# A change to a kernel

A Trainium2 kernel in raw Bass. Each change is traced through the code before it is run; then its result is given, and at the end why.

## The inputs

From the reference program:

~~~python
kernel_name = 'mk_xattn_ffn_d2_seqx_r8_2cc354'
~~~

The reference program's inputs, by name, type and shape:

~~~text
x: float32 [2, 512, 128]
ctx_1024: float32 [2, 77, 128]
L0_xattn_Wq: float32 [128, 128]
L0_xattn_bq: float32 [128]
L0_xattn_Wk: float32 [128, 128]
L0_xattn_bk: float32 [128]
L0_xattn_Wv: float32 [128, 128]
L0_xattn_bv: float32 [128]
L0_xattn_scale: float32 [1, 1, 128]
L0_ffn_Wr: float32 [8, 128]
L0_ffn_W1: float32 [8, 512, 128]
L0_ffn_W2: float32 [8, 128, 256]
L1_xattn_Wq: float32 [128, 128]
L1_xattn_Wkv: float32 [128, 256]
L1_ffn_W1: float32 [512, 128]
L1_ffn_b1: float32 [512]
L1_ffn_W2: float32 [128, 512]
L1_ffn_b2: float32 [128]
~~~

## The kernel

This version passes the check below. Parts that the changes do not touch are left out, as marked.

~~~python
import concourse.bass as bass
from concourse import mybir
from contextlib import ExitStack
import numpy as np
P = 128
B, N_TOK, C = 2, 512, 128
CTX = 77
HEADS = 16
HEAD_DIM = C // HEADS
EXPERTS, FFN = 8, 256
TILES = N_TOK // P
CHUNKS_PER_EXPERT = FFN // P
CHUNKS = EXPERTS * CHUNKS_PER_EXPERT
FF1 = 4 * C
FF1_CHUNKS = FF1 // P
# ... lines 16 to 19 left out
LN_EPS = 1e-5
# ... lines 21 to 29 left out
def build(nc, x, pack, rows, w1, w2, ternary_w, out):
# ... lines 31 to 33 left out
    with ctx:
        def sb(name, shape, dt=f32):
            return ctx.enter_context(nc.sbuf_tensor(name, shape, dt))
        def sem(name):
            return ctx.enter_context(nc.semaphore(name))
        def bank(name):
            return ctx.enter_context(nc.psum_tensor(name, [P, 512], f32))
        def per_half(name, shape, dt=f32):
            return [sb(f"{name}_{h}", shape, dt) for h in range(B)]
# ... lines 43 to 47 left out
        x_in = per_half("x_in", [P, TILES, C])
        def packed(name):
            a, b = PACK[name]
            return small[:, a:b]
        ctxT, ident = packed("ctxT"), packed("ident")
# ... lines 53 to 73 left out
        bq_inv_sp = sb("bq_inv_sp", [P, 1])
# ... lines 75 to 88 left out
        v1 = sb("v1", [CTX, B, C])
        LN = range(8)
        ln_stats = [sb(f"ln_stats_{i}", [P, TILES, 6]) for i in LN]
# ... lines 92 to 104 stand in the diff
        q_inv_eps = per_half("q_inv_eps", [P, TILES])
        den = per_half("den", [P, TILES, HEADS])
# ... lines 107 to 113 stand in the diff
        top8_at = per_half("top8_at", [P, TILES, 8], u32)
        gap = per_half("gap", [P, TILES])
        gap_tanh = per_half("gap_tanh", [P, TILES])
# ... lines 117 to 121 left out
        routeT = per_half("routeT", [2 * EXPERTS, N_TOK], f32r)
        moeT = [sb("moeT", [P, N_TOK])] * B
        x2 = per_half("x2", [P, TILES, C])
# ... lines 125 to 147 stand in the diff
        acc_ps = bank("acc_ps")
# ... lines 149 to 154 stand in the diff
        w1_in = [sem(f"w1_in_{e}") for e in range(EXPERTS)]
        w2_in = [sem(f"w2_in_{e}") for e in range(EXPERTS)]
        ones_set, powers_set, v_ones_set = sem("ones_set"), sem("powers_set"), sem("v_ones_set")
        scale_row_ps, scale_read = sem("scale_row_ps"), sem("scale_read")
# ... lines 159 to 165 left out
        k1T_ps_ready, k1T_ready = sem("k1T_ps_ready"), sem("k1T_ready")
        wqk_ps_ready, wqk_ready = sem("wqk_ps_ready"), sem("wqk_ready")
        v1_ps_ready, v1_ready = sem("v1_ps_ready"), sem("v1_ready")
# ... lines 169 to 198 stand in the diff
            sem("ff_ps_ready"), sem("gelu_ready"), sem("gelu_hi_ready"), sem("gelu_lo_ready"))
        y_ps_ready, y_ready, y_stored = sem("y_ps_ready"), sem("y_ready"), sem("y_stored")
        dve_chain, act_chain, pool_chain = sem("dve_chain"), sem("act_chain"), sem("pool_chain")
        def ln_index(layer, h, which):
            return 4 * layer + 2 * h + which
        block = ctx.enter_context(nc.Block())
        @block.sync
        def _(sp_q):
# ... lines 207 to 219 stand in the diff
                sp_q.wait_ge(y_ready, h + 1)
                sp_q.dma_start(out[:, h, :], yT[h][:, :]).then_inc(y_stored, 16)
            sp_q.wait_ge(y_stored, 16 * B)
        @block.gpsimd
        def _(pool):
            nc.gpsimd.memset(ones[:, :], 1.0).then_inc(ones_set, 1)
            nc.gpsimd.memset(half_power[:, :], 0.5).then_inc(powers_set, 1)
            nc.gpsimd.memset(neg_half_power[:, :], -0.5).then_inc(powers_set, 1)
# ... lines 228 to 236 stand in the diff
                                        ALU.pow).then_inc(k_factor_ready, 1)
            def q_root(h):
# ... lines 239 to 241 left out
            def w_lo(e):
                pool.wait_ge(w_hi_ready, 2 * e + 2)
                nc.gpsimd.tensor_tensor(w1_lo[:, e, :], w1_raw[:, e % RAW, :], w1_hi[:, e, :].bitcast(f32),
                                        ALU.subtract).then_inc(w_lo_ready, 1)
# ... lines 246 to 282 stand in the diff
                act.wait_ge(w1_in[e], 16)
                nc.scalar.activation(w1_hi[:, e, :], w1_raw[:, e % RAW, :], ACT.Copy).then_inc(w_hi_ready, 1)
                act.wait_ge(w2_in[e], 16)
                nc.scalar.activation(w2_hi[:, e, :, :], w2_raw[:, e % RAW, :, :], ACT.Copy).then_inc(w_hi_ready, 1)
# ... lines 287 to 313 left out
            def abs_sums():
                act.wait_ge(tw_in, 16)
                for i in range(2):
                    if i:
                        act.wait_ge(abs_ready, i)
# ... lines 319 to 330 stand in the diff
                nc.scalar.activation(q_sq[h][:, :], q_act[h][:, :], ACT.Square).then_inc(q_sq_ready, 1)
# ... lines 332 to 352 stand in the diff
                if n >= HL:
                    act.wait_ge(w2_done, n - HL + 1)
                nc.scalar.activation(hid_hi[n % HL][:, :], hid[n % AB][:, :], ACT.Copy).then_inc(hid_hi_ready, 1)
            def read_acc(h):
                act.wait_ge(acc_ready, h + 1)
                nc.scalar.activation(moeT[h][:, :], acc_ps[:, :], ACT.Copy).then_inc(moeT_ready, 1)
            def softmax_exp(h):
                act.wait_ge(s_shift_ready, h + 1)
                nc.scalar.activation(s_exp[h][:, :, :], s_shift[h][:, :, :], ACT.Exp,
                                     scale=float(1.0 / np.sqrt(C))).then_inc(s_exp_ready, 1)
            def read_probsT(h):
                act.wait_ge(probsT_ps_ready, h + 1)
                nc.scalar.activation(probsT[h][:, :], side1[0:CTX, :], ACT.Copy).then_inc(probsT_ready, 1)
            def ff_gelu(h, c):
                k = FF1_CHUNKS * h + c
                act.wait_ge(ff_ps_ready, k + 1)
                if h:
                    act.wait_ge(gelu_lo_ready, k - FF1_CHUNKS + 1)
# ... lines 371 to 451 stand in the diff
            links = [0]
# ... lines 453 to 456 left out
            def ln_begin(src, i):
                for t in range(TILES):
                    last = nc.vector.bn_stats(ln_stats[i][:, t, :], src[:, t, :])
                link(last)
# ... lines 461 to 473 stand in the diff
                                                    op0=ALU.max, op1=ALU.add))
# ... lines 475 to 504 left out
            def select_round():
                nc.vector.tensor_tensor(select[:, :, :],
                                        ident[0:2 * EXPERTS, 0:EXPERTS].unsqueeze(2).broadcast_to([2 * EXPERTS, EXPERTS, P]),
                                        ident[0:2 * EXPERTS, EXPERTS:2 * EXPERTS].unsqueeze(2).broadcast_to([2 * EXPERTS, EXPERTS, P]),
                                        ALU.add).then_inc(select_ready, 1)
            def q_second(h):
                dve.wait_ge(q_relu_ready, h + 1)
                nc.vector.tensor_scalar(q_act[h][:, :], q_relu[h][:, :], eps_inv_sp[:, :], None, ALU.add).then_inc(q_act_ready, 1)
            def q_third(h):
                dve.wait_ge(q_sq_ready, h + 1)
                nc.vector.tensor_tensor(q_cube[h][:, :], q_sq[h][:, :], q_act[h][:, :], ALU.mult).then_inc(q_cube_ready, 1)
            def att0_begin(h):
                dve.wait_ge(att0_ps_ready, h + 1)
                link(nc.vector.reciprocal(q_rec[h][:, :], side0[:, 0:TILES]))
                nc.vector.tensor_tensor(q_ratio[h][:, :], side0[:, TILES:2 * TILES], q_rec[h][:, :],
                                        ALU.mult).then_inc(q_ratio_ready, 1)
            def att0_end(h):
# ... lines 522 to 530 left out
                for i, ps in enumerate((side0[:, P:P + 2 * KV_COLS], side1[:, 0:2 * KV_COLS])):
                    nd = ps.rearrange("p (t c) -> p t c", t=2)[:, :, 0:C]
                    last = nc.vector.tensor_tensor(
# ... lines 534 to 536 left out
                        ALU.mult)
                last.then_inc(att0_read, 1)
                dve.wait_ge(att0_read, h + 1)
# ... lines 540 to 546 stand in the diff
                lg = side1[:, 0:TILES * EXPERTS].rearrange("p (t e) -> p t e", t=TILES)
# ... lines 548 to 554 left out
            def route_weights(h):
# ... lines 556 to 572 left out
                nc.vector.tensor_tensor(route_hl[h][:, :, EXPERTS:2 * EXPERTS], route[h][:, :, :],
                                        route_hl[h][:, :, 0:EXPERTS].bitcast(f32), ALU.subtract).then_inc(route_ready, 1)
            def route_T(h):
                dve.wait_ge(routeT_ps_ready, h + 1)
# ... lines 577 to 588 stand in the diff
                    dve.wait_ge(w2_done, n - HL + 1)
                nc.vector.tensor_tensor(hid_lo[n % HL][:, :], hid[n % AB][:, :], hid_hi[n % HL][:, :].bitcast(f32),
                                        ALU.subtract).then_inc(hid_lo_ready, 1)
# ... lines 592 to 596 left out
            def ternary(i):
# ... lines 598 to 600 left out
                nc.vector.scalar_tensor_tensor(out=tern[:, i, :], in0=tw_raw[:, i, :], scalar=t_hi[:, i:i + 1],
# ... lines 602 to 631 stand in the diff
                dve.wait_ge(gelu_hi_ready, k + 1)
                nc.vector.tensor_tensor(gelu_lo[c][:, :], gelu[c][:, :], gelu_hi[c][:, :].bitcast(f32),
# ... lines 634 to 713 stand in the diff
            xn4_rest(1)
            for c in range(FF1_CHUNKS):
                ff_rest(1, c)
# ... lines 717 to 726 stand in the diff
                nc.tensor.matmul(gate_ps[1][:, 0:C], ones[0:1, :], row_sb[:, 4 * C:5 * C],
# ... lines 728 to 746 left out
            def head_sums():
# ... lines 748 to 753 left out
                last.then_inc(kvh_ps_ready, 1)
# ... lines 755 to 766 stand in the diff
                pe.wait_ge(q_sq_ready, h + 1)
# ... lines 768 to 770 left out
                for t in range(TILES):
                    last = nc.tensor.matmul(side0[:, TILES + t:TILES + t + 1], q_six[h][:, t * P:(t + 1) * P], ones[:, 0:1],
# ... lines 773 to 783 stand in the diff
                pe.wait_ge(logits_read, h + 1)
# ... lines 785 to 788 left out
            def spread(g):
# ... lines 790 to 794 left out
                nc.tensor.matmul(spread_ps[:, :], select[:, e, :], routeT[h][:, :], start=True, stop=True).then_inc(spread_ready, 1)
# ... lines 796 to 821 stand in the diff
                e, c = divmod(j, CHUNKS_PER_EXPERT)
# ... lines 823 to 827 left out
                hi, lo = hid_hi[m % HL][:, :], hid_lo[m % HL][:, :]
# ... lines 829 to 831 left out
                if j == CHUNKS - 1:
                    pe.wait_ge(w2_done, m + 1)
# ... lines 834 to 869 stand in the diff
                    pe.wait_ge(y_ready, h)
# ... lines 871 to 873 left out
            def ff_up(h, c):
                pe.wait_ge(xn4_lo_ready, h + 1)
                pe.wait_ge(tern_ready, 2)
# ... lines 877 to 883 stand in the diff
                nc.tensor.matmul(ff_ps[c][:, :], w, xn4_lo[h][:, :], start=True, stop=False)
                nc.tensor.matmul(ff_ps[c][:, :], w, xn4_hi[h][:, :], start=False, stop=True).then_inc(ff_ps_ready, 1)
            def ff_down(h, c):
# ... lines 887 to 891 left out
                if c == FF1_CHUNKS - 1:
                    last.then_inc(y_ps_ready, 1)
# ... lines 894 to 961 stand in the diff
                ff_down(1, c)
# ... lines 963 to 995 left out
~~~

## The check

Each version is built for the chip and then run in the instruction-level simulator with its race detector on. The run must end, and the outputs must be finite and agree with the reference within bounds. A version can fail by a data race, a semaphore race, a deadlock, NaN or inf, wrong values, a read of memory that it has not written, or a refusal by the build. The simulator fills memory that was never written with NaN and refuses most reads of bytes that still belong to an earlier tile.

## Change 1, to the kernel above

~~~diff
--- before.py
+++ after.py
@@ -92,13 +92,14 @@
         ln_mv = [sb(f"ln_mv_{i}", [P, TILES, 2]) for i in LN]
         ln_var = [sb(f"ln_var_{i}", [P, TILES]) for i in LN]
         ln_rstd = [sb(f"ln_rstd_{i}", [P, TILES]) for i in LN]
-        ln_out = [sb(f"ln_out_{i}", [P, TILES, C]) for i in range(2)] * 4
+        ln_out_ring = [sb(f"ln_out_{h}", [P, TILES, C]) for h in range(B)]
+        ln_out = [ln_out_ring[i // 2 % B] for i in LN]
         xn1T = per_half("xn1T", [P, N_TOK])
         q_relu = [sb("q_relu", [P, N_TOK])] * B
         q_act = [sb("q_act", [P, N_TOK])] * B
-        q_sq = [sb("q_sq", [P, N_TOK])] * B
-        q_cube = [sb("q_cube", [P, N_TOK])] * B
-        q_six = [sb("q_six", [P, N_TOK])] * B
+        q_sq = per_half("q_sq", [P, N_TOK])
+        q_cube = per_half("q_cube", [P, N_TOK])
+        q_six = per_half("q_six", [P, N_TOK])
         q_rec = per_half("q_rec", [P, TILES])
         q_ratio = per_half("q_ratio", [P, TILES])
         q_inv = per_half("q_inv", [P, TILES])
@@ -107,7 +108,6 @@
         inv_den = per_half("inv_den", [P, TILES, HEADS])
         x1 = per_half("x1", [P, TILES, C])
         att0 = x1
-        xn2T = [sb("xn2T", [P, N_TOK])] * B
         xn2_hi = per_half("xn2_hi", [P, N_TOK], f32r)
         xn2_lo = per_half("xn2_lo", [P, N_TOK], f32r)
         top8 = per_half("top8", [P, TILES, 8])
@@ -125,23 +125,22 @@
         xn3T = [sb("xn3T", [P, N_TOK])] * B
         s_max = per_half("s_max", [P, TILES])
         s_shift = [sb("s_shift", [P, TILES, CTX])] * B
-        s_exp = [sb("s_exp", [P, TILES, CTX])] * B
+        s_exp = per_half("s_exp", [P, TILES, CTX])
         s_sum = per_half("s_sum", [P, TILES])
         s_inv = per_half("s_inv", [P, TILES])
-        probs = [sb("probs", [P, TILES, CTX])] * B
         probsT = [sb("probsT", [CTX, N_TOK])] * B
-        x3 = per_half("x3", [P, TILES, C])
+        x3 = x1
         xn4_hi = per_half("xn4_hi", [P, N_TOK], f32r)
         xn4_lo = per_half("xn4_lo", [P, N_TOK], f32r)
-        yT = [q_six[0], sb("yT", [P, N_TOK])]
-        SG, SW, AB, HL = 3, 2, 2, 4
+        yT = q_six
+        SG, SW, AB, HL = 3, 3, 3, 4
         silu_g = [sb(f"silu_g_{i}", [P, N_TOK]) for i in range(SG)]
-        silu_w = [sb(f"silu_w_{i}", [P, N_TOK]) for i in range(SW)]
+        gated = [sb(f"gated_{i}", [P, N_TOK]) for i in range(SW)]
         hid = [sb(f"hid_{i}", [P, N_TOK]) for i in range(AB)]
         hid_hi = [sb(f"hid_hi_{i}", [P, N_TOK], f32r) for i in range(HL)]
         hid_lo = [sb(f"hid_lo_{i}", [P, N_TOK], f32r) for i in range(HL)]
         route_b = [sb(f"route_b_{i}", [P, N_TOK]) for i in range(2)]
-        gelu = [q_relu[0], q_act[0], q_sq[0], q_cube[0]]
+        gelu = [q_relu[0], q_act[0], q_sq[0], q_sq[1]]
         gelu_hi, gelu_lo = hid_hi, hid_lo
         gate_ps = [bank("gate_ps_0"), bank("gate_ps_1")]
         val_ps = [bank("val_ps_0"), bank("val_ps_1")]
@@ -149,6 +148,8 @@
         spread_ps = bank("spread_ps")
         side0 = bank("side0")
         side1 = bank("side1")
+        layer1_ps = [side0, acc_ps]
+        q_ps = [side1, gate_ps[1]]
         ff_ps = [gate_ps[0], gate_ps[1], val_ps[0], val_ps[1]]
         small_in, rows_in, tw_in = sem("small_in"), sem("rows_in"), sem("tw_in")
         x_loaded = [sem(f"x_loaded_{h}") for h in range(B)]
@@ -169,30 +170,28 @@
         abs_ready, abs_ps_ready, tern_ready, select_ready = (
             sem("abs_ready"), sem("abs_ps_ready"), sem("tern_ready"), sem("select_ready"))
         w_hi_ready, w_lo_ready = sem("w_hi_ready"), sem("w_lo_ready")
-        var_ready, rstd_ready, ln_ready = sem("var_ready"), sem("rstd_ready"), sem("ln_ready")
-        lnT_ps_ready = sem("lnT_ps_ready")
+        var_ready, rstd_ready, ln_ready, lnT_ps_ready = (
+            [sem(f"{name}_{i}") for i in LN] for name in ("var_ready", "rstd_ready", "ln_ready", "lnT_ps_ready"))
         xn1T_ready, q_ps_ready, q_relu_ready, q_act_ready = (
             sem("xn1T_ready"), sem("q_ps_ready"), sem("q_relu_ready"), sem("q_act_ready"))
         q_sq_ready, q_cube_ready, q_six_ready = (
             sem("q_sq_ready"), sem("q_cube_ready"), sem("q_six_ready"))
         att0_ps_ready, q_ratio_ready, q_inv_ready, att0_read = (
             sem("att0_ps_ready"), sem("q_ratio_ready"), sem("q_inv_ready"), sem("att0_read"))
-        xn2T_ready, xn2_hi_ready, xn2_lo_ready = (
-            sem("xn2T_ready"), sem("xn2_hi_ready"), sem("xn2_lo_ready"))
+        xn2_hi_ready, xn2_lo_ready = sem("xn2_hi_ready"), sem("xn2_lo_ready")
         logits_ready, logits_read, gap_ready, gap_tanh_ready = (
             sem("logits_ready"), sem("logits_read"), sem("gap_ready"), sem("gap_tanh_ready"))
         route_ready, routeT_ps_ready, routeT_ready = (
             sem("route_ready"), sem("routeT_ps_ready"), sem("routeT_ready"))
         spread_ready, route_b_ready = sem("spread_ready"), sem("route_b_ready")
         gate_ready, val_ready = sem("gate_ready"), sem("val_ready")
-        silu_ready, silu_w_ready, hid_ready = sem("silu_ready"), sem("silu_w_ready"), sem("hid_ready")
+        silu_ready, gated_ready, hid_ready = sem("silu_ready"), sem("gated_ready"), sem("hid_ready")
         hid_hi_ready, hid_lo_ready, w2_done = sem("hid_hi_ready"), sem("hid_lo_ready"), sem("w2_done")
         acc_ready, moeT_ready, moe_ps_ready, x2_ready = (
             sem("acc_ready"), sem("moeT_ready"), sem("moe_ps_ready"), sem("x2_ready"))
         xn3T_ready, score_ps_ready, s_shift_ready, s_exp_ready = (
             sem("xn3T_ready"), sem("score_ps_ready"), sem("s_shift_ready"), sem("s_exp_ready"))
-        probs_ready, probsT_ps_ready, probsT_ready = (
-            sem("probs_ready"), sem("probsT_ps_ready"), sem("probsT_ready"))
+        probsT_ps_ready, probsT_ready = sem("probsT_ps_ready"), sem("probsT_ready")
         att1_ps_ready, x3_ready = sem("att1_ps_ready"), sem("x3_ready")
         xn4_hi_ready, xn4_lo_ready = sem("xn4_hi_ready"), sem("xn4_lo_ready")
         ff_ps_ready, gelu_ready, gelu_hi_ready, gelu_lo_ready = (
@@ -207,13 +206,12 @@
             sp_q.dma_start(x_in[0][:, :, :], x[0].rearrange("(p t) c -> p t c", t=TILES)).then_inc(x_loaded[0], 16)
             sp_q.dma_start(row_sb[:, :], rows).then_inc(rows_in, 16)
             sp_q.dma_start(small[:, :], pack).then_inc(small_in, 16)
+            sp_q.dma_start(x_in[1][:, :, :], x[1].rearrange("(p t) c -> p t c", t=TILES)).then_inc(x_loaded[1], 16)
             for e in range(EXPERTS):
                 if e >= RAW:
                     sp_q.wait_ge(w_lo_ready, 2 * (e - RAW) + 2)
                 sp_q.dma_start(w1_raw[:, e % RAW, :], w1[:, e, :]).then_inc(w1_in[e], 16)
                 sp_q.dma_start(w2_raw[:, e % RAW, :, :], w2[:, e, :, :]).then_inc(w2_in[e], 16)
-                if e == 1:
-                    sp_q.dma_start(x_in[1][:, :, :], x[1].rearrange("(p t) c -> p t c", t=TILES)).then_inc(x_loaded[1], 16)
                 if e == RAW - 1:
                     sp_q.dma_start(tw_raw[:, :, :], ternary_w).then_inc(tw_in, 16)
             for h in range(B):
@@ -228,9 +226,9 @@
             nc.gpsimd.memset(v_ones[:, :, C:KV_COLS], 1.0).then_inc(v_ones_set, 1)
             pool.wait_ge(powers_set, 2)
             def rstd(i):
-                pool.wait_ge(var_ready, i + 1)
+                pool.wait_ge(var_ready[i], 1)
                 nc.gpsimd.tensor_tensor(ln_rstd[i][:, :], ln_var[i][:, :], neg_half_power[:, 0:TILES],
-                                        ALU.pow).then_inc(rstd_ready, 1)
+                                        ALU.pow).then_inc(rstd_ready[i], 1)
             def k_root():
                 pool.wait_ge(k_ratio_ready, 1)
                 nc.gpsimd.tensor_tensor(k_factor[:, :], k_ratio[:, :], half_power[0:CTX, 0:B],
@@ -246,37 +244,46 @@
                 nc.gpsimd.tensor_tensor(w2_lo[:, e, :, :], w2_raw[:, e % RAW, :, :], w2_hi[:, e, :, :].bitcast(f32),
                                         ALU.subtract).then_inc(w_lo_ready, 1)
             def weigh(n):
-                pool.wait_ge(silu_ready, n + 1)
+                pool.wait_ge(gated_ready, n + 1)
                 pool.wait_ge(route_b_ready, n // CHUNKS_PER_EXPERT + 1)
-                if n >= SW:
-                    pool.wait_ge(hid_ready, n - SW + 1)
-                nc.gpsimd.tensor_tensor(silu_w[n % SW][:, :], silu_g[n % SG][:, :],
+                if n >= AB:
+                    pool.wait_ge(hid_lo_ready, n - AB + 1)
+                nc.gpsimd.tensor_tensor(hid[n % AB][:, :], gated[n % SW][:, :],
                                         route_b[(n // CHUNKS_PER_EXPERT) % 2][:, :],
-                                        ALU.mult).then_inc(silu_w_ready, 1)
+                                        ALU.mult).then_inc(hid_ready, 1)
+            def ff_round(h, c):
+                k = FF1_CHUNKS * h + c
+                pool.wait_ge(gelu_ready, k + 1)
+                if h:
+                    pool.wait_ge(y_ps_ready, h)
+                else:
+                    pool.wait_ge(w2_done, B * CHUNKS - HL + c + 1)
+                nc.gpsimd.tensor_scalar(gelu_hi[c][:, :], gelu[c][:, :], 1.0, 0.0, ALU.mult, ALU.add).then_inc(gelu_hi_ready, 1)
             rstd(ln_index(0, 0, 0))
             k_root()
+            rstd(ln_index(0, 1, 0))
             w_lo(0)
             q_root(0)
             w_lo(1)
             rstd(ln_index(0, 0, 1))
             w_lo(2)
-            w_lo(3)
             for n in range(B * CHUNKS):
                 weigh(n)
-                if n == 0:
-                    rstd(ln_index(0, 1, 0))
-                if n in (1, 3, 5, 7):
-                    w_lo(4 + n // 2)
-                if n == 7:
+                if n % 2 == 0 and n < 10:
+                    w_lo(3 + n // 2)
+                if n == 1:
                     q_root(1)
-                if n == 9:
+                if n == 4:
                     rstd(ln_index(0, 1, 1))
-                if n == 21:
+                if n == 20:
                     rstd(ln_index(1, 0, 0))
-                if n == 28:
-                    rstd(ln_index(1, 0, 1))
+            rstd(ln_index(1, 0, 1))
             rstd(ln_index(1, 1, 0))
+            for c in range(FF1_CHUNKS):
+                ff_round(0, c)
             rstd(ln_index(1, 1, 1))
+            for c in range(FF1_CHUNKS):
+                ff_round(1, c)
         @block.scalar
         def _(act):
             def w_hi(e):
@@ -319,12 +326,12 @@
                     nc.scalar.activation(below[:, :], tw_raw[:, i, :], ACT.Abs,
                                          accum_out=abs_sum[:, i:i + 1]).then_inc(abs_ready, 1)
             def copy_T(dst, src, i, done):
-                act.wait_ge(lnT_ps_ready, i + 1)
+                act.wait_ge(lnT_ps_ready[i], 1)
                 nc.scalar.activation(dst[:, :], src[:, :], ACT.Copy).then_inc(done, 1)
             def q_first(h):
                 act.wait_ge(q_ps_ready, h + 1)
                 act.wait_ge(sp_ready, 1)
-                nc.scalar.activation(q_relu[h][:, :], side1[:, :], ACT.Relu, bias=bq_inv_sp[:, :],
+                nc.scalar.activation(q_relu[h][:, :], q_ps[h][:, :], ACT.Relu, bias=bq_inv_sp[:, :],
                                      scale=inv_sp[:, C:C + 1]).then_inc(q_relu_ready, 1)
             def q_square(h):
                 act.wait_ge(q_act_ready, h + 1)
@@ -332,21 +339,18 @@
             def q_sixth(h):
                 act.wait_ge(q_cube_ready, h + 1)
                 nc.scalar.activation(q_six[h][:, :], q_cube[h][:, :], ACT.Square).then_inc(q_six_ready, 1)
-            def xn2_round(h):
-                act.wait_ge(xn2T_ready, h + 1)
-                nc.scalar.activation(xn2_hi[h][:, :], xn2T[h][:, :], ACT.Copy).then_inc(xn2_hi_ready, 1)
             def route_tanh(h):
                 act.wait_ge(gap_ready, h + 1)
                 nc.scalar.activation(gap_tanh[h][:, :], gap[h][:, :], ACT.Tanh, scale=0.5).then_inc(gap_tanh_ready, 1)
             def silu(n):
                 act.wait_ge(gate_ready, n + 1)
                 if n >= SG:
-                    act.wait_ge(silu_w_ready, n - SG + 1)
+                    act.wait_ge(gated_ready, n - SG + 1)
                 nc.scalar.activation(silu_g[n % SG][:, :], gate_ps[n % 2][:, :], ACT.Silu).then_inc(silu_ready, 1)
             def read_spread(g):
                 act.wait_ge(spread_ready, g + 1)
                 if g >= 2:
-                    act.wait_ge(silu_w_ready, CHUNKS_PER_EXPERT * (g - 1))
+                    act.wait_ge(hid_ready, CHUNKS_PER_EXPERT * (g - 1))
                 nc.scalar.activation(route_b[g % 2][:, :], spread_ps[:, :], ACT.Copy).then_inc(route_b_ready, 1)
             def hid_round(n):
                 act.wait_ge(hid_ready, n + 1)
@@ -371,81 +375,68 @@
                 a, _b = PACK["b1"]
                 nc.scalar.activation(gelu[c][:, :], ff_ps[c][:, :], ACT.Gelu,
                                      bias=small[:, a + c:a + c + 1]).then_inc(gelu_ready, 1)
-            def ff_round(h, c):
-                k = FF1_CHUNKS * h + c
-                act.wait_ge(gelu_ready, k + 1)
-                if h:
-                    act.wait_ge(y_ps_ready, h)
-                else:
-                    act.wait_ge(w2_done, B * CHUNKS - HL + c + 1)
-                nc.scalar.activation(gelu_hi[c][:, :], gelu[c][:, :], ACT.Copy).then_inc(gelu_hi_ready, 1)
             def finish(h):
                 act.wait_ge(y_ps_ready, h + 1)
                 a, b = PACK["b2"]
                 nc.scalar.activation(yT[h][:, :], spread_ps[:, :], ACT.Identity, bias=small[:, a:b]).then_inc(y_ready, 1)
+            nc.scalar.preload_act_table_set("natural_log_exp_and_others")
             softplus()
             copy_T(xn1T[0], side0, ln_index(0, 0, 0), xn1T_ready)
             k_squares(k_div, k_sq, k_div_ready, 0, k_sq_ready)
+            q_first(0)
+            q_square(0)
             k_squares(k_cube, k_six, k_cube_ready, 1, k_six_ready)
-            q_first(0)
             w_hi(0)
-            q_square(0)
             q_sixth(0)
+            copy_T(xn1T[1], spread_ps, ln_index(0, 1, 0), xn1T_ready)
             ctx1_reads()
             w_hi(1)
+            w_hi(2)
+            q_first(1)
+            q_square(1)
+            q_sixth(1)
             wqk_read()
-            w_hi(2)
-            copy_T(xn2T[0], side0, ln_index(0, 0, 1), xn2T_ready)
-            xn2_round(0)
-            route_tanh(0)
-            w_hi(3)
+            copy_T(xn2_hi[0], side0, ln_index(0, 0, 1), xn2_hi_ready)
             for n in range(B * CHUNKS):
                 silu(n)
-                if n % CHUNKS_PER_EXPERT == 0:
+                if n == 0:
+                    route_tanh(0)
+                    w_hi(3)
+                if n % CHUNKS_PER_EXPERT == 0 and n:
                     read_spread(n // CHUNKS_PER_EXPERT)
-                if n in (0, 1, 2, 3):
-                    w_hi(4 + n)
-                if n >= 1:
-                    hid_round(n - 1)
-                if n == 3:
-                    copy_T(xn1T[1], side0, ln_index(0, 1, 0), xn1T_ready)
-                if n == 4:
-                    q_first(1)
-                if n == 5:
-                    q_square(1)
-                if n == 6:
-                    q_sixth(1)
+                if n == 1:
+                    read_spread(0)
+                if n in (2, 4, 6, 8):
+                    w_hi(3 + n // 2)
+                if n >= 2:
+                    hid_round(n - 2)
+                if n == 7:
+                    copy_T(xn2_hi[1], side0, ln_index(0, 1, 1), xn2_hi_ready)
+                if n == 9:
+                    route_tanh(1)
                 if n == 11:
-                    copy_T(xn2T[1], side0, ln_index(0, 1, 1), xn2T_ready)
-                    xn2_round(1)
-                if n == 12:
-                    route_tanh(1)
-                if n == 14:
                     abs_sums()
                 if n == 19:
                     read_acc(0)
-                if n == 23:
+                if n == 24:
                     copy_T(xn3T[0], side1, ln_index(1, 0, 0), xn3T_ready)
-                if n == 25:
+                if n == 27:
                     softmax_exp(0)
-                if n == 26:
+                if n == 29:
                     read_probsT(0)
-                if n == 30:
-                    copy_T(xn4_hi[0], side0, ln_index(1, 0, 1), xn4_hi_ready)
+            hid_round(B * CHUNKS - 2)
             hid_round(B * CHUNKS - 1)
+            read_acc(1)
+            copy_T(xn4_hi[0], side0, ln_index(1, 0, 1), xn4_hi_ready)
+            copy_T(xn3T[1], side1, ln_index(1, 1, 0), xn3T_ready)
+            softmax_exp(1)
             for c in range(FF1_CHUNKS):
                 ff_gelu(0, c)
-            read_acc(1)
-            for c in range(FF1_CHUNKS):
-                ff_round(0, c)
-            copy_T(xn3T[1], side1, ln_index(1, 1, 0), xn3T_ready)
+            read_probsT(1)
             finish(0)
-            softmax_exp(1)
-            read_probsT(1)
-            copy_T(xn4_hi[1], side0, ln_index(1, 1, 1), xn4_hi_ready)
+            copy_T(xn4_hi[1], acc_ps, ln_index(1, 1, 1), xn4_hi_ready)
             for c in range(FF1_CHUNKS):
                 ff_gelu(1, c)
-                ff_round(1, c)
             finish(1)
         @block.vector
         def _(dve):
@@ -461,13 +452,12 @@
                 for t in range(TILES):
                     last = nc.vector.bn_aggr(ln_mv[i][:, t, :], ln_stats[i][:, t, :])
                 link(last)
-                nc.vector.tensor_scalar(ln_var[i][:, :], ln_mv[i][:, :, 1], LN_EPS, None, ALU.add).then_inc(var_ready, 1)
+                nc.vector.tensor_scalar(ln_var[i][:, :], ln_mv[i][:, :, 1], LN_EPS, None, ALU.add).then_inc(var_ready[i], 1)
             def ln_end(src, i):
-                dve.wait_ge(rstd_ready, i + 1)
-                for t in range(TILES):
-                    last = nc.vector.tensor_scalar(ln_out[i][:, t, :], src[:, t, :], ln_mv[i][:, t, 0:1],
-                                                   ln_rstd[i][:, t:t + 1], ALU.subtract, ALU.mult)
-                last.then_inc(ln_ready, 1)
+                dve.wait_ge(rstd_ready[i], 1)
+                for t in range(TILES):
+                    nc.vector.tensor_scalar(ln_out[i][:, t, :], src[:, t, :], ln_mv[i][:, t, 0:1],
+                                            ln_rstd[i][:, t:t + 1], ALU.subtract, ALU.mult).then_inc(ln_ready[i], 1)
             def softplus_end():
                 dve.wait_ge(sp_ln_ready, 1)
                 link(nc.vector.scalar_tensor_tensor(out=sp[:, :], in0=sp_in[:, :], scalar=0.0, in1=sp_ln[:, :],
@@ -540,7 +530,7 @@
                 link(nc.vector.tensor_tensor(x1[h][:, :, :], x_in[h][:, :, :], att0[h][:, :, :], ALU.add))
             def xn2_rest(h):
                 dve.wait_ge(xn2_hi_ready, h + 1)
-                nc.vector.tensor_tensor(xn2_lo[h][:, :], xn2T[h][:, :], xn2_hi[h][:, :].bitcast(f32),
+                nc.vector.tensor_tensor(xn2_lo[h][:, :], side0[:, :], xn2_hi[h][:, :].bitcast(f32),
                                         ALU.subtract).then_inc(xn2_lo_ready, 1)
             def route_top(h):
                 dve.wait_ge(logits_ready, h + 1)
@@ -577,12 +567,11 @@
                 nc.vector.tensor_copy(routeT[h][:, :], side1[0:2 * EXPERTS, :]).then_inc(routeT_ready, 1)
             def hidden(n):
                 dve.wait_ge(val_ready, n + 1)
-                dve.wait_ge(silu_w_ready, n + 1)
-                if n >= AB:
-                    dve.wait_ge(hid_hi_ready, n - AB + 1)
-                    dve.wait_ge(hid_lo_ready, n - AB + 1)
-                nc.vector.tensor_tensor(hid[n % AB][:, :], val_ps[n % 2][:, :], silu_w[n % SW][:, :],
-                                        ALU.mult).then_inc(hid_ready, 1)
+                dve.wait_ge(silu_ready, n + 1)
+                if n >= SW:
+                    dve.wait_ge(hid_ready, n - SW + 1)
+                nc.vector.tensor_tensor(gated[n % SW][:, :], val_ps[n % 2][:, :], silu_g[n % SG][:, :],
+                                        ALU.mult).then_inc(gated_ready, 1)
             def hidden_rest(n):
                 dve.wait_ge(hid_hi_ready, n + 1)
                 if n >= HL:
@@ -602,30 +591,29 @@
                                                in1=below[:, :], op0=ALU.is_gt, op1=ALU.subtract).then_inc(tern_ready, 1)
             def add_moe(h):
                 dve.wait_ge(moe_ps_ready, h + 1)
-                nc.vector.tensor_tensor(x2[h][:, :, :], side0[:, :].rearrange("p (t c) -> p t c", t=TILES),
+                nc.vector.tensor_tensor(x2[h][:, :, :], layer1_ps[h][:, :].rearrange("p (t c) -> p t c", t=TILES),
                                         x1[h][:, :, :], ALU.add).then_inc(x2_ready, 1)
                 dve.wait_ge(x2_ready, h + 1)
             def softmax_shift(h):
                 dve.wait_ge(score_ps_ready, h + 1)
-                sc = side0[:, 0:TILES * CTX].rearrange("p (t k) -> p t k", t=TILES)
+                sc = layer1_ps[h][:, 0:TILES * CTX].rearrange("p (t k) -> p t k", t=TILES)
                 link(nc.vector.tensor_reduce(s_max[h][:, :], sc, AX.X, ALU.max))
                 nc.vector.tensor_tensor(s_shift[h][:, :, :], sc, s_max[h][:, :].unsqueeze(2).broadcast_to([P, TILES, CTX]),
                                         ALU.subtract).then_inc(s_shift_ready, 1)
-            def softmax_end(h):
+            def softmax_sum(h):
                 dve.wait_ge(s_exp_ready, h + 1)
                 link(nc.vector.tensor_reduce(s_sum[h][:, :], s_exp[h][:, :, :], AX.X, ALU.add))
                 link(nc.vector.reciprocal(s_inv[h][:, :], s_sum[h][:, :]))
-                nc.vector.tensor_tensor(probs[h][:, :, :], s_exp[h][:, :, :],
-                                        s_inv[h][:, :].unsqueeze(2).broadcast_to([P, TILES, CTX]),
-                                        ALU.mult).then_inc(probs_ready, 1)
             def add_att1(h):
                 dve.wait_ge(att1_ps_ready, h + 1)
-                nc.vector.tensor_tensor(x3[h][:, :, :], side0[:, :].rearrange("p (t c) -> p t c", t=TILES),
-                                        x2[h][:, :, :], ALU.add).then_inc(x3_ready, 1)
-                dve.wait_ge(x3_ready, h + 1)
+                for t in range(TILES):
+                    nc.vector.scalar_tensor_tensor(out=x3[h][:, t, :], in0=layer1_ps[h][:, t * P:(t + 1) * P],
+                                                   scalar=s_inv[h][:, t:t + 1], in1=x2[h][:, t, :],
+                                                   op0=ALU.mult, op1=ALU.add).then_inc(x3_ready, 1)
+                dve.wait_ge(x3_ready, TILES * (h + 1))
             def xn4_rest(h):
                 dve.wait_ge(xn4_hi_ready, h + 1)
-                nc.vector.tensor_tensor(xn4_lo[h][:, :], side0[:, :], xn4_hi[h][:, :].bitcast(f32),
+                nc.vector.tensor_tensor(xn4_lo[h][:, :], layer1_ps[h][:, :], xn4_hi[h][:, :].bitcast(f32),
                                         ALU.subtract).then_inc(xn4_lo_ready, 1)
             def ff_rest(h, c):
                 k = FF1_CHUNKS * h + c
@@ -634,80 +622,81 @@
                                         ALU.subtract).then_inc(gelu_lo_ready, 1)
             dve.wait_ge(x_loaded[0], 16)
             ln_begin(x_in[0], ln_index(0, 0, 0))
+            ln_end(x_in[0], ln_index(0, 0, 0))
             dve.wait_ge(small_in, 16)
-            ln_end(x_in[0], ln_index(0, 0, 0))
             softplus_end()
             keys_first()
+            dve.wait_ge(x_loaded[1], 16)
             keys_cube()
+            q_second(0)
+            ln_begin(x_in[1], ln_index(0, 1, 0))
+            q_third(0)
             keys_ratio()
-            q_second(0)
             keys_end()
-            q_third(0)
+            ln_end(x_in[1], ln_index(0, 1, 0))
             kv_mask()
-            select_round()
+            q_second(1)
             att0_begin(0)
+            q_third(1)
             att0_end(0)
             ln_begin(x1[0], ln_index(0, 0, 1))
+            select_round()
             ln_end(x1[0], ln_index(0, 0, 1))
-            dve.wait_ge(x_loaded[1], 16)
-            ln_begin(x_in[1], ln_index(0, 1, 0))
             xn2_rest(0)
-            route_top(0)
-            route_weights(0)
-            route_T(0)
             for n in range(B * CHUNKS):
                 hidden(n)
-                if n >= 1:
-                    hidden_rest(n - 1)
+                if n == 0:
+                    route_top(0)
                 if n == 1:
-                    ln_end(x_in[1], ln_index(0, 1, 0))
+                    route_weights(0)
+                    route_T(0)
+                if n >= 2:
+                    hidden_rest(n - 2)
+                if n == 3:
+                    att0_begin(1)
                 if n == 4:
-                    q_second(1)
-                if n == 5:
-                    q_third(1)
-                if n == 7:
-                    att0_begin(1)
-                if n == 8:
                     att0_end(1)
                     ln_begin(x1[1], ln_index(0, 1, 1))
+                if n == 5:
+                    ln_end(x1[1], ln_index(0, 1, 1))
+                if n == 8:
+                    xn2_rest(1)
+                if n == 9:
+                    route_top(1)
                 if n == 10:
-                    ln_end(x1[1], ln_index(0, 1, 1))
+                    route_weights(1)
                 if n == 12:
-                    xn2_rest(1)
-                    route_top(1)
+                    route_T(1)
                 if n == 13:
-                    route_weights(1)
-                if n == 14:
-                    route_T(1)
-                if n == 16:
                     thresholds()
                     ternary(0)
-                if n == 17:
+                if n == 14:
                     ternary(1)
                 if n == 20:
                     add_moe(0)
                     ln_begin(x2[0], ln_index(1, 0, 0))
-                if n == 22:
+                if n == 21:
                     ln_end(x2[0], ln_index(1, 0, 0))
-                if n == 24:
+                if n == 26:
                     softmax_shift(0)
-                if n == 25:
-                    softmax_end(0)
-                if n == 27:
+                if n == 28:
+                    softmax_sum(0)
+                if n == 31:
                     add_att1(0)
                     ln_begin(x3[0], ln_index(1, 0, 1))
-                if n == 29:
-                    ln_end(x3[0], ln_index(1, 0, 1))
-                if n == 30:
-                    xn4_rest(0)
+            hidden_rest(B * CHUNKS - 2)
             hidden_rest(B * CHUNKS - 1)
+            ln_end(x3[0], ln_index(1, 0, 1))
             add_moe(1)
             ln_begin(x2[1], ln_index(1, 1, 0))
+            xn4_rest(0)
             ln_end(x2[1], ln_index(1, 1, 0))
-            for c in range(FF1_CHUNKS):
+            softmax_shift(1)
+            for c in range(2):
                 ff_rest(0, c)
-            softmax_shift(1)
-            softmax_end(1)
+            softmax_sum(1)
+            for c in range(2, FF1_CHUNKS):
+                ff_rest(0, c)
             add_att1(1)
             ln_begin(x3[1], ln_index(1, 1, 1))
             ln_end(x3[1], ln_index(1, 1, 1))
@@ -717,10 +706,10 @@
         @block.tensor
         def _(pe):
             def ln_T(dst, i):
-                pe.wait_ge(ln_ready, i + 1)
-                for t in range(TILES):
+                for t in range(TILES):
+                    pe.wait_ge(ln_ready[i], t + 1)
                     last = nc.tensor.transpose(dst[:, t * P:(t + 1) * P], ln_out[i][:, t, :], ident)
-                last.then_inc(lnT_ps_ready, 1)
+                last.then_inc(lnT_ps_ready[i], 1)
             def bias_rows():
                 pe.wait_ge(ones_set, 1)
                 pe.wait_ge(rows_in, 16)
@@ -755,12 +744,18 @@
             def q_project(h):
                 pe.wait_ge(xn1T_ready, h + 1)
                 if h:
-                    pe.wait_ge(routeT_ready, h)
-                nc.tensor.matmul(side1[:, :], packed("Wq0"), xn1T[h][:, :], start=True, stop=True).then_inc(q_ps_ready, 1)
+                    pe.wait_ge(scale_read, 1)
+                    pe.wait_ge(act_chain, 1)
+                nc.tensor.matmul(q_ps[h][:, :], packed("Wq0"), xn1T[h][:, :], start=True, stop=True).then_inc(q_ps_ready, 1)
             def att0_products(h):
                 pe.wait_ge(kvh_ready, 1)
                 pe.wait_ge(q_cube_ready, h + 1)
-                pe.wait_ge(q_relu_ready, h + 1)
+                if h:
+                    pe.wait_ge(routeT_ready, h)
+                    pe.wait_ge(xn2_lo_ready, h)
+                else:
+                    pe.wait_ge(q_relu_ready, 1)
+                    pe.wait_ge(xn1T_ready, 1)
                 for t in range(TILES):
                     ps = side0[:, P + t * KV_COLS:P + (t + 1) * KV_COLS] if t < 2 else side1[:, (t - 2) * KV_COLS:(t - 1) * KV_COLS]
                     nc.tensor.matmul(ps, q_cube[h][:, t * P:(t + 1) * P], kv_heads[:, h, :], start=True, stop=True)
@@ -773,11 +768,13 @@
                                             start=True, stop=True)
                 last.then_inc(att0_ps_ready, 1)
             def router(h):
-                pe.wait_ge(xn2T_ready, h + 1)
+                pe.wait_ge(xn2_lo_ready, h + 1)
                 pe.wait_ge(att0_read, h + 1)
                 for t in range(TILES):
-                    last = nc.tensor.matmul(side1[:, t * EXPERTS:(t + 1) * EXPERTS], xn2T[h][:, t * P:(t + 1) * P],
-                                            packed("WrT"), start=True, stop=True)
+                    for part in (xn2_lo, xn2_hi):
+                        last = nc.tensor.matmul(side1[:, t * EXPERTS:(t + 1) * EXPERTS],
+                                                part[h][:, t * P:(t + 1) * P].bitcast(f32), packed("WrT"),
+                                                start=(part is xn2_lo), stop=(part is xn2_hi))
                 last.then_inc(logits_ready, 1)
             def route_turn(h):
                 pe.wait_ge(route_ready, h + 1)
@@ -796,26 +793,26 @@
             def up(ps, h, e, col, done):
                 hi, lo = w1_hi[:, e, col:col + P], w1_lo[:, e, col:col + P]
                 nc.tensor.matmul(ps, lo, xn2_hi[h][:, :], start=True, stop=False)
-                nc.tensor.matmul(ps, hi, xn2_lo[h][:, :], start=False, stop=False)
-                nc.tensor.matmul(ps, hi, xn2_hi[h][:, :], start=False, stop=True).then_inc(done, 1)
+                nc.tensor.matmul(ps, hi, xn2_hi[h][:, :], start=False, stop=False)
+                pe.wait_ge(xn2_lo_ready, h + 1)
+                nc.tensor.matmul(ps, hi, xn2_lo[h][:, :], start=False, stop=True).then_inc(done, 1)
             def chunk_up(n):
                 h, j = divmod(n, CHUNKS)
                 e, c = divmod(j, CHUNKS_PER_EXPERT)
-                pe.wait_ge(xn2_lo_ready, h + 1)
+                pe.wait_ge(xn2_hi_ready, h + 1)
                 if h == 0:
                     pe.wait_ge(w_lo_ready, 2 * e + 2)
                 if n == 0:
                     pe.wait_ge(kv_read, 1)
                     pe.wait_ge(wqk_ready, 1)
                 if n == 1:
-                    pe.wait_ge(scale_read, 1)
-                    pe.wait_ge(act_chain, 1)
+                    pe.wait_ge(q_relu_ready, 2)
                     pe.wait_ge(v1_ready, 1)
                 if n >= 2:
                     pe.wait_ge(silu_ready, n - 1)
                 up(gate_ps[n % 2][:, :], h, e, FFN + c * P, gate_ready)
                 if n >= 2:
-                    pe.wait_ge(hid_ready, n - 1)
+                    pe.wait_ge(gated_ready, n - 1)
                 up(val_ps[n % 2][:, :], h, e, c * P, val_ready)
             def chunk_down(m):
                 h, j = divmod(m, CHUNKS)
@@ -834,36 +831,36 @@
                     pe.sem_inc(acc_ready, 1)
             def ternary_sum():
                 pe.wait_ge(abs_ready, 2)
-                pe.wait_ge(xn2T_ready, B)
+                pe.wait_ge(xn2_lo_ready, B)
                 nc.tensor.matmul(side0[:, 0:2], ones[:, :], abs_sum[:, :], start=True, stop=True).then_inc(abs_ps_ready, 1)
             def moe_turn(h):
                 pe.wait_ge(moeT_ready, h + 1)
                 if h == 0:
                     pe.wait_ge(tern_ready, 1)
                 for t in range(TILES):
-                    last = nc.tensor.transpose(side0[:, t * P:(t + 1) * P], moeT[h][:, t * P:(t + 1) * P], ident)
+                    last = nc.tensor.transpose(layer1_ps[h][:, t * P:(t + 1) * P], moeT[h][:, t * P:(t + 1) * P], ident)
                 last.then_inc(moe_ps_ready, 1)
             def scores(h):
                 pe.wait_ge(xn3T_ready, h + 1)
                 pe.wait_ge(x2_ready, h + 1)
                 pe.wait_ge(wqk_ready, 1)
                 for t in range(TILES):
-                    last = nc.tensor.matmul(side0[:, t * CTX:(t + 1) * CTX], xn3T[h][:, t * P:(t + 1) * P],
+                    last = nc.tensor.matmul(layer1_ps[h][:, t * CTX:(t + 1) * CTX], xn3T[h][:, t * P:(t + 1) * P],
                                             wq_k1T[:, h * CTX:(h + 1) * CTX], start=True, stop=True)
                 last.then_inc(score_ps_ready, 1)
             def probs_turn(h):
-                pe.wait_ge(probs_ready, h + 1)
-                for t in range(TILES):
-                    last = nc.tensor.transpose(side1[0:CTX, t * P:(t + 1) * P], probs[h][:, t, :], ident)
+                pe.wait_ge(s_exp_ready, h + 1)
+                for t in range(TILES):
+                    last = nc.tensor.transpose(side1[0:CTX, t * P:(t + 1) * P], s_exp[h][:, t, :], ident)
                 last.then_inc(probsT_ps_ready, 1)
             def att1_products(h):
                 pe.wait_ge(probsT_ready, h + 1)
                 for t in range(TILES):
-                    last = nc.tensor.matmul(side0[:, t * C:(t + 1) * C], probsT[h][:, t * P:(t + 1) * P], v1[:, h, :],
+                    last = nc.tensor.matmul(layer1_ps[h][:, t * C:(t + 1) * C], probsT[h][:, t * P:(t + 1) * P], v1[:, h, :],
                                             start=True, stop=True)
                 last.then_inc(att1_ps_ready, 1)
             def residual_T(h):
-                pe.wait_ge(x3_ready, h + 1)
+                pe.wait_ge(x3_ready, TILES * (h + 1))
                 if h == 0:
                     pe.wait_ge(route_b_ready, B * EXPERTS)
                 else:
@@ -877,7 +874,7 @@
                 if h == 0:
                     pe.wait_ge(silu_ready, B * CHUNKS)
                     if c >= 2:
-                        pe.wait_ge(hid_ready, B * CHUNKS)
+                        pe.wait_ge(gated_ready, B * CHUNKS)
                 else:
                     pe.wait_ge(gelu_ready, c + 1)
                 w = tern[:, 0, c * P:(c + 1) * P]
@@ -894,68 +891,63 @@
             bias_rows()
             ctx0_keys_values()
             ln_T(side0, ln_index(0, 0, 0))
+            q_project(0)
             ctx1_keys_values()
-            q_project(0)
+            ln_T(spread_ps, ln_index(0, 1, 0))
+            head_sums()
+            q_project(1)
             ctx1_wq_keys()
-            head_sums()
-            pe.wait_ge(xn1T_ready, 1)
             att0_products(0)
             pe.wait_ge(att0_read, 1)
             ln_T(side0, ln_index(0, 0, 1))
-            router(0)
-            route_turn(0)
             for n in range(B * CHUNKS):
-                if n % CHUNKS_PER_EXPERT == 0:
-                    spread(n // CHUNKS_PER_EXPERT)
                 chunk_up(n)
+                if n == 0:
+                    router(0)
+                if n == 1:
+                    route_turn(0)
+                    spread(0)
+                if n % CHUNKS_PER_EXPERT == 1 and n + 1 < B * CHUNKS:
+                    spread(n // CHUNKS_PER_EXPERT + 1)
                 if n >= W2_LAG:
                     chunk_down(n - W2_LAG)
                 if n == 2:
-                    pe.wait_ge(xn2T_ready, 1)
-                    ln_T(side0, ln_index(0, 1, 0))
-                if n == 3:
-                    q_project(1)
-                if n == 7:
                     att0_products(1)
-                if n == 10:
+                if n == 6:
                     pe.wait_ge(att0_read, 2)
                     ln_T(side0, ln_index(0, 1, 1))
+                if n == 8:
+                    router(1)
                 if n == 11:
-                    router(1)
-                if n == 13:
                     route_turn(1)
-                if n == 15:
+                if n == 12:
                     ternary_sum()
                 if n == 19:
                     moe_turn(0)
-                if n == 22:
+                if n == 23:
                     pe.wait_ge(routeT_ready, 2)
                     ln_T(side1, ln_index(1, 0, 0))
-                if n == 23:
+                if n == 25:
                     scores(0)
-                if n == 25:
+                if n == 28:
                     probs_turn(0)
-                if n == 26:
+                if n == 30:
                     att1_products(0)
-                if n == 29:
-                    ln_T(side0, ln_index(1, 0, 1))
-            residual_T(0)
-            ff_up(0, 0)
-            ff_up(0, 1)
             for m in range(B * CHUNKS - W2_LAG, B * CHUNKS):
                 chunk_down(m)
-            ff_up(0, 2)
-            ff_up(0, 3)
-            pe.wait_ge(xn4_lo_ready, 1)
             moe_turn(1)
+            residual_T(0)
+            ln_T(side0, ln_index(1, 0, 1))
             for c in range(FF1_CHUNKS):
-                ff_down(0, c)
+                ff_up(0, c)
             ln_T(side1, ln_index(1, 1, 0))
             scores(1)
             probs_turn(1)
+            for c in range(FF1_CHUNKS):
+                ff_down(0, c)
             att1_products(1)
             residual_T(1)
-            ln_T(side0, ln_index(1, 1, 1))
+            ln_T(acc_ps, ln_index(1, 1, 1))
             for c in range(FF1_CHUNKS):
                 ff_up(1, c)
             for c in range(FF1_CHUNKS):
~~~

### Trace

1. Hunks in order.
   - Buffers: `ln_out` is indexed by half; `q_sq`, `q_cube`, `q_six`, `s_exp` become per half; `xn2T`, `probs` go; `x3 = x1`; `yT = q_six`; `gated` replaces `silu_w`, with SW and AB at 3; `gelu[3]` is `q_sq[1]`.
   - Banks: `layer1_ps = [side0, acc_ps]`, `q_ps = [side1, gate_ps[1]]`.
   - Semaphores: four layer-norm ones become lists of 8; `gated_ready` replaces `silu_w_ready`; `xn2T_ready`, `probs_ready` go.
   - SP: the load of `x_in[1]` moves ahead of the weights.
   - Pool: `weigh` writes `hid`; `ff_round` arrives; the schedule moves.
   - ACT: a table preload, direct copies into `xn2_hi`, a new schedule.
   - DVE: per-tile increments in `ln_end`, `hidden` writes `gated`, `add_att1` scales by `s_inv`, a new schedule.
   - PE: per-tile waits in `ln_T`, a two-part router, reordered `up`, a new schedule.

2. Is each ring of the MoE chain guarded? `silu(n)` waits `gated_ready >= n-2`; its slot was read by hidden(n-3), count n-2. `hidden(n)` waits `hid_ready >= n-2`, so weigh(n-3) has read `gated[n%3]`. `weigh(n)` waits `hid_lo_ready >= n-2`; hidden_rest(n-3) waited for `hid_hi_ready`, so both readers of `hid[n%3]` are done. First guarded trip n=3 needs 1 of each; n=31 needs 29. `read_spread(g)` waits `hid_ready >= 2(g-1)`; group g-2 ends at chunk 2g-3, count 2g-2. For PSUM, `gate_ps[n%2]` waits `silu_ready` n-1 and `val_ps[n%2]` waits `gated_ready` n-1. All match.

3. Can Pool lock at n=1, where `q_root(1)` follows weigh(1)? It needs DVE's att0_begin(1) at n=3. That needs hidden(3), with `hid_ready >= 1`, and hidden_rest(1), with `hid_hi_ready >= 2`. hid_round(1) at ACT n=3 needs weigh(1), which precedes `q_root(1)`. PE issues `att0_products(1)` at n=2, needing `routeT_ready` 1 from DVE n=1 and `xn2_lo_ready` 1. chunk_up(3) needs w_lo(1), done before the loop. No cycle.

4. The first trips elsewhere. weigh(0) needs `route_b_ready` 1 from `read_spread(0)` at ACT n=1, after silu(1). PE reaches `spread(0)` after chunk_up(1) and `route_turn(0)`; DVE reaches `route_weights(0)` after hidden(1), which needs no `hid`. `route_tanh(0)` at ACT n=0 waits for route_top(0), after hidden(0) only. w_lo(3) at Pool n=0 needs w_hi(3) at ACT n=0; w_lo(4) needs w_hi(4) at ACT n=2. w_lo(7) lands at Pool n=8 and chunk_up(14) needs it. No cycle.

5. Middle trips. rstd(3) at Pool n=4 needs DVE's `ln_begin` at n=4, behind hidden_rest(2); hid_round(2) needs weigh(2), already issued. `ln_end` is at DVE n=5, ln_T at PE n=6, the copy at ACT n=7, `xn2_rest(1)` at DVE n=8, where chunk_up(8) precedes `router(1)`. Layer 1: read_acc(0) and moe_turn(0) at 19, DVE 20, rstd(4) at Pool 20, ln_end at 21, PE 23, ACT 24, scores 25, shift 26, exp 27, PE 28, ACT 29, PE 30, DVE 31. Each producer is at or before its consumer. `W2_LAG` is left out; any lag up to 4 puts chunk_down(15) at or before PE n=19.

6. Does the tail close? ACT: hid_round(30), (31), read_acc(1), the `xn4_hi[0]` copy, the `xn3T[1]` copy, softmax_exp(1), four gelus. DVE's ln_end(5) needs rstd(5), which Pool issues after weigh(31); add_moe(1) needs moe_turn(1), which PE issues first. xn4_rest(0) releases ff_up, then ln_T(side1), scores(1), softmax_shift(1) and softmax_exp(1) follow. ff_down(0) needs Pool's rounds and the four ff_rest, all ahead of add_att1(1) on DVE. rstd(7) follows ff_round(0, 3) on Pool and does not block it. residual_T(1) waits `y_ready` 1; finish(0) waits only for `y_ps_ready` 1. It ends.

7. `side0` and `side1`. Without `xn2T`, DVE reads `side0` in `xn2_rest`, after `xn2_hi_ready`, hence after ACT's read. The next PE writers are att0_products(1), with `pe.wait_ge(xn2_lo_ready, h)`, and ternary_sum, with `xn2_lo_ready` at B. For `side1`, att0_products(1) waits `routeT_ready` 1; ln_T(side1, 4) waits 2; probs_turn waits `s_exp_ready`, which follows `xn3T` being read out. The lifted `xn1T_ready` wait reappears in the `else` branch with `q_relu_ready` 1.

8. `acc_ps` as a second layer-1 bank. moe_turn(1) waits `moeT_ready` 2, so read_acc(1) is done. scores(1) waits `x2_ready` 2; att1_products(1) waits `probsT_ready` 2, downstream of softmax_shift(1); ln_T(acc_ps) waits for LN output derived from add_att1(1). The Trainium skill's PSUM page makes two engines on one bank and quadrant an error, reads included; these waits separate each pair.

9. `gate_ps[1]` and `spread_ps` early. `q_project(1)` overwrites the scale row and now carries `scale_read` and `act_chain`; chunk_up(1) then waits `q_relu_ready` 2. ln_T(spread_ps) is read by ACT before `xn1T_ready` 2, which q_project(1) awaits, so spread(0) is later. Which banks ctx1_keys_values and head_sums write is in lines left out; `v1_ready` stays on chunk_up(1). No printed line shows a clash.

10. Aliased SBUF. `q_relu` single: q_first(1) follows q_square(0), which waited for q_second(0)'s read. `q_act`: q_second(1) follows q_third(0), which waited `q_sq_ready` 1, and the `link` in keys_ratio between them covers q_third(0)'s own read. `gelu[3] = q_sq[1]`: q_sixth(1) waited for q_third(1)'s read, and ff_gelu waits `ff_ps_ready`, which PE raises after its own read in att0_products(1). `yT` on `q_six`: finish is downstream of PE's reads. `x3 = x1`: x1's last read is add_moe, waited on by `x2_ready`. `ln_out[0]` serves i=0,1,4,5, and each rewrite depends on data computed from the previous transpose. s_shift, xn3T, probsT and moeT close likewise through s_exp, s_shift, PE order and lnT_ps.

11. `ff_round` on Pool: SBUF to SBUF, legal. It waits `w2_done >= 29+c`; `hid_hi[c]` was last used by chunk 28+c. At h=1 it waits `y_ps_ready` 1. ff_gelu(1, c) waits `gelu_lo_ready`, and ff_rest(0, c) itself followed Pool's read.

12. Values. `router` sums lo and hi with `start` on lo only, each column group closing before the next. `up` opens with the lo weight and adds xn2_lo last; chunk_up waits `xn2_hi_ready`. `add_att1` multiplies each query row by `s_inv`, equal to normalising before; one PSUM tensor input per DVE instruction. `s_inv` passes through `link`. Increments 4 per half match `TILES * (h + 1)`.

13. SBUF growth: 6144+1232+2048+2048 added, 2048+1232+4096+2048 removed, net 2 KiB per partition. `preload_act_table_set` names a set listed by the Trainium skill's ScalarE page; whether the builder has the call is not shown.

14. No fault found. The riskiest new access is DVE's `xn2_rest` read of `side0` against att0_products(1); `pe.wait_ge(xn2_lo_ready, h)` closes it. Unseen bank assignments of the context products remain. The forecast is a pass.

Verdict before the run: it passes the check (chance of passing: 78 in 100).

### Result

The version passed the check.

## Why change 1 passed

A near version deadlocked:

~~~text
DeadlockException: Deadlock detected!
simulate(): machine quiescent with 29 timeline(s) still parked — deadlock:
  core 0 I-1123: parked on SemWait { wait: SyncWait { sync_type: semaphore, id: 215, ant_name: Some("moe_ps_ready"), wait_mode: sem_ge_imm, wait_value: Some(2), wait_reg: None }, receive_overhead_ns: 7 }
  core 0 I-1935: parked on SemWait { wait: SyncWait { sync_type: semaphore, id: 226, ant_name: Some("xn4_lo_ready"), wait_mode: sem_ge_imm, wait_value: Some(1), wait_reg: None }, receive_overhead_ns: 12 }
[cut]
~~~

From that version to this one (the hunks that bear on the fault; 6 others are left out):

~~~diff
--- before.py
+++ after.py
@@ -149,4 +149,5 @@
         side0 = bank("side0")
         side1 = bank("side1")
+        layer1_ps = [side0, acc_ps]
         q_ps = [side1, gate_ps[1]]
         ff_ps = [gate_ps[0], gate_ps[1], val_ps[0], val_ps[1]]
@@ -591,10 +592,10 @@
             def add_moe(h):
                 dve.wait_ge(moe_ps_ready, h + 1)
-                nc.vector.tensor_tensor(x2[h][:, :, :], side0[:, :].rearrange("p (t c) -> p t c", t=TILES),
+                nc.vector.tensor_tensor(x2[h][:, :, :], layer1_ps[h][:, :].rearrange("p (t c) -> p t c", t=TILES),
                                         x1[h][:, :, :], ALU.add).then_inc(x2_ready, 1)
                 dve.wait_ge(x2_ready, h + 1)
             def softmax_shift(h):
                 dve.wait_ge(score_ps_ready, h + 1)
-                sc = side0[:, 0:TILES * CTX].rearrange("p (t k) -> p t k", t=TILES)
+                sc = layer1_ps[h][:, 0:TILES * CTX].rearrange("p (t k) -> p t k", t=TILES)
                 link(nc.vector.tensor_reduce(s_max[h][:, :], sc, AX.X, ALU.max))
                 nc.vector.tensor_tensor(s_shift[h][:, :, :], sc, s_max[h][:, :].unsqueeze(2).broadcast_to([P, TILES, CTX]),
@@ -838,5 +839,5 @@
                     pe.wait_ge(tern_ready, 1)
                 for t in range(TILES):
-                    last = nc.tensor.transpose(side0[:, t * P:(t + 1) * P], moeT[h][:, t * P:(t + 1) * P], ident)
+                    last = nc.tensor.transpose(layer1_ps[h][:, t * P:(t + 1) * P], moeT[h][:, t * P:(t + 1) * P], ident)
                 last.then_inc(moe_ps_ready, 1)
             def scores(h):
@@ -935,9 +936,7 @@
             for m in range(B * CHUNKS - W2_LAG, B * CHUNKS):
                 chunk_down(m)
+            moe_turn(1)
             residual_T(0)
-            pe.wait_ge(x3_ready, TILES)
             ln_T(side0, ln_index(1, 0, 1))
-            pe.wait_ge(xn4_lo_ready, 1)
-            moe_turn(1)
             for c in range(FF1_CHUNKS):
                 ff_up(0, c)
~~~

The riskiest place is the end of the MoE loop, where PE and DVE each hold work for both halves.

In the near version PE ran `ln_T(side0, ln_index(1, 0, 1))`, then `pe.wait_ge(xn4_lo_ready, 1)`, then `moe_turn(1)`. With `moe_turn` writing `side0`, that wait kept it off the bank until `xn4_rest(0)` had read it. DVE issues `add_moe(1)`, `ln_begin(x2[1], ...)`, then `xn4_rest(0)`, and `add_moe(1)` waits for `moe_ps_ready` at 2, which only `moe_turn(1)` raises. PE waited for DVE's later instruction and DVE for PE's. The message shows exactly these two parked waits: I-1123 on `moe_ps_ready` at 2 and I-1935 on `xn4_lo_ready` at 1.

Here `moe_turn(1)` comes before `residual_T(0)` and writes `layer1_ps[1]`, which is `acc_ps`. It needs only `moeT_ready` at 2, which `read_acc(1)` gives after reading that bank. So it shares no bank with half 0's `side0`, and the `xn4_lo_ready` wait can go.

The deciding rule comes from the code: queues issue in order, so a wait must not precede the instruction that its own signal depends on.

The trace in hindsight. The forecast was right. Step 6 decided it: "add_moe(1) needs moe_turn(1), which PE issues first" is the order whose reversal hung the near version, and step 8 gives the waits that make `acc_ps` usable. Step 14 ranked the `xn2_rest` read of `side0` as riskiest, while the near run broke at the tail. Step 5 rested on the left-out `W2_LAG`, step 9 on left-out bank assignments of the context products, and step 13 left open whether the builder has `preload_act_table_set`. The pass settles these three for the build and simulator only; the chip was not run.

To carry over. When work for two halves is interleaved on several in-order queues, follow each bank-protecting wait to its signal and check that the signalling engine is not first held by something issued after that wait. If it is, separate banks for the halves can remove the wait, as here.
